# A change to a kernel

A Trainium2 kernel in Tile. Each change is traced through the code before it is run; then its result is given, and at the end why.

## The inputs

From the reference program:

~~~python
kernel_name = 'mk_decoder_preln_d2_seqx_r8_54b733'
~~~

The reference program's inputs, by name, type and shape:

~~~text
x: float32 [64, 64, 128]
ctx_1024: float32 [64, 64, 128]
mask_1x1xSxS2_bk0: bool [1, 1, 64, 64]
L0_attn_w_dw: float32 [128, 3]
L0_attn_w_pw: float32 [128, 128]
L0_attn_w_qkv: float32 [384, 128]
L0_attn_w_o: float32 [128, 128]
L0_attn_w_gate: float32 [128, 128]
L0_attn_b_gate: float32 [128]
L0_attn_ln_g: float32 [128]
L0_attn_ln_b: float32 [128]
L0_attn_w_moe_gate: float32 [4, 128]
L0_attn_w1: float32 [4, 512, 128]
L0_attn_b1: float32 [4, 512]
L0_attn_w2: float32 [4, 128, 512]
L0_attn_b2: float32 [4, 128]
L0_xattn_g1: float32 [128]
L0_xattn_b1: float32 [128]
L0_xattn_g2: float32 [128]
L0_xattn_b2: float32 [128]
L0_xattn_Wq: float32 [128, 1024]
L0_xattn_Wkv: float32 [128, 2048]
L0_xattn_Wout: float32 [1024, 128]
L0_ffn_router_w: float32 [8, 128]
L0_ffn_rg: float32 [8, 128, 512]
L0_ffn_ru: float32 [8, 128, 512]
L0_ffn_rd: float32 [8, 512, 128]
L0_ffn_sg: float32 [128, 1024]
L0_ffn_su: float32 [128, 1024]
L0_ffn_sd: float32 [1024, 128]
L1_attn_Wq: float32 [128, 128]
L1_attn_bq: float32 [128]
L1_attn_Wk: float32 [128, 128]
L1_attn_bk: float32 [128]
L1_attn_Wv: float32 [128, 128]
L1_attn_bv: float32 [128]
L1_attn_Wo: float32 [128, 128]
L1_attn_bo: float32 [128]
L1_xattn_Wq: float32 [128, 1024]
L1_xattn_Wk: float32 [128, 1024]
L1_xattn_Wv: float32 [128, 1024]
L1_xattn_Wo: float32 [1024, 128]
L1_xattn_rel_bias: float32 [16, 32]
L1_ffn_router_w: float32 [8, 128]
L1_ffn_router_b: float32 [8]
L1_ffn_expert_w: float32 [8, 128, 128]
L1_ffn_expert_b: float32 [8, 128]
~~~

## The kernel

This version passes the check below. Parts that the changes do not touch are left out, as marked.

~~~python
from contextlib import ExitStack
import concourse.bass as bass
import concourse.tile as tile
from concourse import mybir
from concourse._compat import with_exitstack
F32 = mybir.dt.float32
I32 = mybir.dt.int32
U8 = mybir.dt.uint8
AF = mybir.ActivationFunctionType
ALU = mybir.AluOpType
AX = mybir.AxisListType.X
PSUM = bass.MemoryType.PSUM
DRAM = bass.MemoryType.DRAM
P = 128
D = 128
S = 64
NB = 64
NTOK = NB * S
NG = 8
TG = 4
EPS = 1e-5
# ... lines 22 to 24 left out
E1 = 8
CAP = max(int(1.25 * NTOK / E1), 1)
NSLOT = E1 * CAP
C_ID, C_BT, C_ST, C_ONE = 0, 128, 256, 384
C_COS, C_SIN, C_CAUS, C_HM, C_BM = 512, 520, 528, 592, 608
C_REV, C_SLOT, C_TRASH, C_MHALF = 610, 618, 626, 658
C_N = 662
A_DW, A_LNG, A_LNB, A_MG, A_B1 = 0, 3, 4, 5, 9
A_PW, A_QK, A_V, A_O, A_G = 25, 153, 665, 793, 921
# ... lines 34 to 36 left out
R1_BV, R1_BO, R1_RB, R1_EB = 0, 128, 256, 264
R1_N = 1288
L_BQ, L_BK, L_RW, L_Q, L_K, L_V, L_O = 0, 1, 2, 10, 138, 266, 394
L_N = 522
@with_exitstack
def decoder(ctx: ExitStack, tc: tile.TileContext, io: dict, out: bass.AP):
    nc = tc.nc
    fixed = [False]
    def in_order(ins):
        return tc.keep_in_program_order(ins) if fixed[0] else ins
    def mm(*args, **kwargs):
# ... lines 48 to 53 stand in the diff
    def at(slot, place, f, *args):
        todo.setdefault((slot, place), []).append((f, args))
    def run_todo():
        fixed[0] = True
        for key in sorted(todo):
            for f, args in todo[key]:
                f(*args)
        fixed[0] = False
        todo.clear()
    const = ctx.enter_context(tc.tile_pool(name="const", bufs=1))
    resid = ctx.enter_context(tc.tile_pool(name="resid", bufs=1))
    dram = ctx.enter_context(tc.tile_pool(name="dram", bufs=1, space=DRAM))
    cst = const.tile([P, C_N], F32, tag="cst", name="cst")
    nc.sync.dma_start(out=cst, in_=io["cst"])
    ident = cst[:, C_ID : C_ID + P]
    ones = cst[:, C_ONE : C_ONE + P]
    ones_row = cst[0:1, C_ONE : C_ONE + P]
    x_in = io["x"].rearrange("(g i b) s d -> g (b s) i d", g=NG, i=TG)
    c_in = io["ctx"].rearrange("(g i b) s d -> g (b s) i d", g=NG, i=TG)
    o_out = out.rearrange("(g i b) s d -> g (b s) i d", g=NG, i=TG)
    xres = [resid.tile([P, TG, D], F32, tag=f"x{g}", name=f"x{g}") for g in range(NG)]
    sidx = resid.tile([P, NG * TG, 2], I32, tag="sidx", name="sidx")
    gidx = resid.tile([P, NG * TG, 2], I32, tag="gidx", name="gidx")
    wtop = resid.tile([P, NG * TG, 2], F32, tag="wtop", name="wtop")
    xg_dram = dram.tile([NSLOT, D], F32, tag="xg", name="xg_dram")
    y_dram = dram.tile([NSLOT + 1, D], F32, tag="yd", name="y_dram")
    banks = {}
    def psum_pool(stack, name, **bufs):
        assert sum(bufs.values()) == 8
        banks.update(bufs, pool=stack.enter_context(tc.tile_pool(name=name, bufs=2, space=PSUM)))
# ... lines 84 to 100 stand in the diff
        nc.vector.tensor_tensor(out=v2, in0=r, in1=r, op=ALU.mult)
# ... lines 102 to 114 stand in the diff
        return ap.unsqueeze(2).to_broadcast([ap.shape[0], ap.shape[1], n])
    def mid(ap, n):
        return ap.unsqueeze(1).to_broadcast([ap.shape[0], n, ap.shape[1]])
    def split_b(pt):
        return pt.rearrange("p i t -> p (i t)").rearrange("p (b t) -> p b t", b=8)
    def glu(dst, w_g, w_u, c, rhs, n, pool, nm):
        pg = psum("sc", [P, n], f"gg_{nm}")
        mm(pg, lhsT=w_g[:, c * P : (c + 1) * P], rhs=rhs, start=True, stop=True)
        pu = psum("mm", [P, n], f"gu_{nm}")
        mm(pu, lhsT=w_u[:, c * P : (c + 1) * P], rhs=rhs, start=True, stop=True)
        th = pool.tile([P, n], F32, tag="th", name=f"gth_{nm}")
        nc.scalar.activation(th, pg, AF.Tanh, scale=0.5)
# ... lines 127 to 144 stand in the diff
    wp1 = ctx.enter_context(tc.tile_pool(name="w1", bufs=1))
    layer0 = ctx.enter_context(ExitStack())
    wp0 = layer0.enter_context(tc.tile_pool(name="w0", bufs=1))
    pa = ExitStack()
    wpa = pa.enter_context(tc.tile_pool(name="w0a", bufs=1))
    nc.sync.dma_start(out=xres[0], in_=x_in[0])
    wa = wpa.tile([P, A_N], F32, tag="wa", name="wa")
    nc.sync.dma_start(out=wa, in_=io["wa"])
# ... lines 153 to 162 left out
    for g in range(1, NG):
        nc.sync.dma_start(out=xres[g], in_=x_in[g])
# ... lines 165 to 170 left out
    rwT = wp0.tile([P, E1], F32, tag="rwT", name="rwT")
# ... lines 172 to 178 left out
    wl = wp1.tile([P, L_N], F32, tag="wl", name="wl")
    nc.sync.dma_start(out=wl, in_=io["wl"])
    rows1 = wp1.tile([1, R1_EB], F32, tag="rows1", name="rows1")
    nc.sync.dma_start(out=rows1, in_=io["rows1"][:, 0:R1_EB])
    eb = wp1.tile([E1, D], F32, tag="eb", name="eb")
    nc.sync.dma_start(
        out=eb, in_=io["rows1"][0, R1_EB : R1_EB + E1 * D].rearrange("(e d) -> e d", d=D)
# ... lines 186 to 198 left out
    ew = wp1.tile([P, E1 * D], F32, tag="ew", name="ew")
    nc.sync.dma_start(out=ew, in_=io["ew"])
    with pa:
        psum_pool(pa, "psA", mm=2, sc=2, tp=1, av=1, ph=2)
        sm = pa.enter_context(tc.tile_pool(name="smA", bufs=2))
        fk = pa.enter_context(tc.tile_pool(name="fkA", bufs=2))
        wk = pa.enter_context(tc.tile_pool(name="wkA", bufs=2))
        big = pa.enter_context(tc.tile_pool(name="bigA", bufs=2))
        zero = big.tile([P, 512], F32, tag="hid", name="zero", bufs=3)
        nc.gpsimd.memset(zero, 0.0)
        for n in range(NSLOT // 512):
# ... lines 210 to 212 left out
        nc.sync.dma_start(out=y_dram[NSLOT : NSLOT + 1, :], in_=zero[0:1, 0:D])
        def once(shape, nm):
            return sm.tile(shape, F32, tag=nm, name=nm, bufs=1)
        bgh = once([P, 1], "bgh")
        nc.vector.tensor_scalar(bgh, bg, 0.5, None, ALU.mult)
        hm4 = once([P, 4], "hm4a")
        nc.vector.tensor_reduce(
            out=hm4, in_=cst[:, C_HM : C_HM + 16].rearrange("p (r c) -> p c r", c=4), axis=AX, op=ALU.add
        )
        bt = cst[:, C_BT : C_BT + P]
# ... lines 223 to 225 left out
        for k, col in enumerate((C_COS, C_SIN)):
            tab = once([P, 16, 8], f"tab{k}")
            nc.vector.tensor_copy(tab, mid(cst[:, col : col + 8], 16))
            pt = psum("tp", [P, P], f"rot{k}")
            nc.tensor.transpose(pt, tab.rearrange("p h d -> p (h d)"), ident)
            t = once([P, S], f"rot{k}")
            nc.vector.tensor_copy(t, pt[:, 0:S])
            rot.append(mid(t, 8))
        vz = []
        for n in range(2):
            v = big.tile([P, 8, 8, 2, 9], F32, tag=f"vz{n}", name=f"vza{n}", bufs=1)
            for u in range(2):
                for w in range(2):
                    rs = slice(S * u, S * u + S)
                    if u == w:
                        nc.gpsimd.memset(v[rs, :, :, w, 8:9], 1.0)
                    else:
                        nc.gpsimd.memset(v[rs, :, :, w, :], 0.0)
            vz.append(v)
# ... lines 245 to 247 left out
        def phi_rotated(x1T, k, nm):
            ts = []
            for w in range(2):
                pq = psum("mm", [P, 8, S], f"pq_{nm}{w}")
                col = A_QK + P * (2 * w + k)
                mm(flat(pq), lhsT=wa[:, col : col + P], rhs=flat(x1T), start=True, stop=True)
                t = wk.tile([P, 8, S], F32, tag=f"t{w}", name=f"t{w}_{nm}")
                nc.vector.tensor_tensor(out=t, in0=pq, in1=rot[w], op=ALU.mult)
                ts.append(t)
# ... lines 257 to 260 left out
            ph = fk.tile([P, 8, S], F32, tag=f"phi{k}", name=f"phi_{nm}")
            nc.vector.scalar_tensor_tensor(ph, z, 0.0, e, ALU.max, ALU.add)
            return ph
        def l0_attn(g):
            x4 = xres[g]
            mv = ln_stats(sm, x4, f"a{g}")
            r = inv_sqrt(sm, mv[:, :, 1], EPS, f"a{g}")
            h0 = fk.tile([P, TG, D], F32, tag="h0", name=f"h0_{g}")
            normalise(h0, x4, mv, r)
            pt = transpose4(h0, f"a{g}")
            hp = fk.tile([P, 8, S + 2], F32, tag="hp", name=f"hp_{g}")
            nc.gpsimd.memset(hp[:, :, 0:2], 0.0)
            nc.scalar.copy(
                hp[:, :, 2 : S + 2], split_b(pt)
            )
            y = fk.tile([P, 8, S], F32, tag="y", name=f"y_{g}")
            nc.vector.tensor_scalar(y, hp[:, :, 2 : S + 2], wa[:, A_DW + 2 : A_DW + 3], None, ALU.mult)
            for t in (1, 0):
                nc.vector.scalar_tensor_tensor(
                    y, hp[:, :, t : t + S], wa[:, A_DW + t : A_DW + t + 1], y, ALU.mult, ALU.add
# ... lines 281 to 283 left out
            x1T = fk.tile([P, 8, S], F32, tag="x1T", name=f"x1T_{g}")
# ... lines 285 to 288 left out
            qx = big.tile([P, 2, 2, 512], F32, tag="qx", name=f"qxa_{g}", bufs=1)
            for u in range(2):
                for e in range(2):
                    c = 2 * e + u
                    if u:
                        nc.vector.tensor_scalar(qx[:, u, e, :], flat(phq), hm4[:, c : c + 1], None, ALU.mult)
# ... lines 295 to 309 left out
            for u in range(2):
                rs = slice(S * u, S * u + S)
                nc.scalar.copy(v[rs, :, :, u, 0:8], pv[rs])
            yn = fk.tile([P, TG, 8, 2, 8], F32, tag="yn", name=f"yn_{g}")
            for hb in range(2):
                sT = []
                for rp in range(2):
                    psc = [psum("sc", [P, 4, 2, S], f"sc_{g}_{hb}_{rp}_{r}") for r in range(2)]
                    for n4 in range(4):
                        ts_ = slice((4 * hb + n4) * S, (4 * hb + n4 + 1) * S)
                        for r in range(2):
                            rs = slice(32 * (2 * rp + r), 32 * (2 * rp + r) + 32)
# ... lines 322 to 360 left out
            pt = transpose4(yn.rearrange("p i j u m -> p i (j u m)"), f"at{g}")
# ... lines 362 to 372 left out
            po = psum("mm", [P, 512], f"po_{g}")
# ... lines 374 to 382 left out
            mv = ln_stats(sm, x2, f"m{g}")
# ... lines 384 to 387 left out
            pt = transpose4(hn, f"m{g}")
            hT = fk.tile([P, TG, P], F32, tag="hT", name=f"hT_{g}")
# ... lines 390 to 392 left out
            pl = psum("mm", [P, TG, E0], f"pl_{g}")
# ... lines 394 to 406 left out
            pb = psum("mm", [P, TG, D], f"pb_{g}")
# ... lines 408 to 411 left out
        def l0_experts(g, hTf, gw):
            x4 = xres[g]
            for ex in range(E0):
                hid = big.tile([P, 4, 512], F32, tag="hid", name=f"hid_{g}_{ex}", bufs=3)
                for c in range(4):
                    ph = psum("ph", [P, 512], f"ph_{g}_{ex}_{c}")
                    mm(ph, lhsT=w1T[:, ex, c * P : (c + 1) * P], rhs=hTf, start=True, stop=True)
                    col = A_B1 + ex * 4 + c
# ... lines 420 to 438 left out
    with ExitStack() as pa:
        psum_pool(pa, "psX", mm=3, sc=2, tp=1, av=2)
        sm = pa.enter_context(tc.tile_pool(name="smX", bufs=2))
        io_p = pa.enter_context(tc.tile_pool(name="ioX", bufs=2))
        fk = pa.enter_context(tc.tile_pool(name="fkX", bufs=1))
        wk = pa.enter_context(tc.tile_pool(name="wkX", bufs=2))
        big = pa.enter_context(tc.tile_pool(name="bigX", bufs=1))
        wqk = big.tile([P, 16, D], F32, tag="wqk", name="wqk")
        wvo = big.tile([P, 16, D], F32, tag="wvo", name="wvo")
        def by_features(w, t, nm):
            for h in range(2):
                pt = transpose4(w[:, 512 * h : 512 * h + 512].rearrange("p (c d) -> p c d", d=P), f"w{nm}{h}")
# ... lines 451 to 460 left out
        for nm, dst, left, right in (("qk", wqk, wqT, wkT), ("vo", wvo, wvT, wout)):
# ... lines 462 to 484 left out
        def latent_rows(s):
            g, x4 = s.g, xres[s.g]
            mv = ln_stats(sm, x4, f"l{g}")
# ... lines 488 to 493 left out
        def context_rows(s):
            g = s.g
            mv = ln_stats(sm, s.cg, f"c{g}")
# ... lines 497 to 499 left out
        def keys_by_feature(s, k):
            if k:
                s.kvT = fk.tile([P, 8, 2, S], F32, tag="kvT", name=f"kvT_{s.g}", bufs=2)
            pt = transpose4(s.ll if k else s.cn, f"{'l' if k else 'c'}{s.g}")
# ... lines 504 to 510 left out
        def keys_by_row(s, h):
            if h == 0:
                s.kvN = fk.tile([P, 8, D], F32, tag="kvN", name=f"kvN_{s.g}", bufs=2)
            pt = transpose4(s.kvT[:, 4 * h : 4 * h + 4].rearrange("p b c t -> p b (c t)"), f"n{s.g}_{h}")
            nc.scalar.copy(s.kvN[:, 4 * h : 4 * h + 4, :], pt)
        def queries(s, hg, h):
# ... lines 517 to 545 left out
        def keys_first(s, b, hf):
            nm = f"{s.g}_{b}_{hf}"
            pt = transpose4(s.pr[b, hf], f"p{nm}")
            s.pT[hf] = wk.tile([P, 4, P], F32, tag="pT", name=f"pT_{nm}", bufs=2)
# ... lines 550 to 562 left out
        def output(s, i):
# ... lines 564 to 572 left out
            xt = xres[s.g][:, i, :]
            nc.vector.tensor_tensor(out=xt, in0=pz, in1=xt, op=ALU.add)
        def ffn_rows(s):
            g, x4 = s.g, xres[s.g]
            mv = ln_stats(sm, x4, f"f{g}")
            r = inv_sqrt(sm, mv[:, :, 1], EPS, f"f{g}")
            s.xf = io_p.tile([P, TG, D], F32, tag="xf", name=f"xf_{g}")
            normalise(s.xf, x4, mv, r)
            s.rr = inv_sqrt(sm, var_after(sm, mv[:, :, 1], r, f"f{g}"), EPS32, f"f2{g}")
        def ffn_features(s):
            pt = transpose4(s.xf, f"f{s.g}")
            s.xfT = fk.tile([P, TG, P], F32, tag="xfT", name=f"xfT_{s.g}", bufs=2)
            nc.scalar.copy(s.xfT, pt)
        def ffn_route(s):
            g = s.g
            ts_ = slice(TG * g, TG * g + TG)
            pl = psum("mm", [P, TG, E1], f"rl_{g}")
            for i in range(TG):
                mm(pl[:, i, :], lhsT=s.xfT[:, i, :], rhs=rwT, start=True, stop=True)
            lg = sm.tile([P, TG, E1], F32, tag="lg", name=f"lg_{g}")
            nc.vector.tensor_tensor(out=lg, in0=pl, in1=bcast(s.rr, E1), op=ALU.mult)
            e = exp_shifted(sm, lg, E1, f"f{g}")
            top = sm.tile([P, TG, 2], F32, tag="top", name=f"top_{g}")
            nc.vector.tensor_reduce(out=top[:, :, 0], in_=e, axis=AX, op=ALU.max)
            oh1 = first_max(sm, e, top[:, :, 0], E1, f"f1{g}")
            nc.vector.scalar_tensor_tensor(e, oh1, -2.0, e, ALU.mult, ALU.add)
            nc.vector.tensor_reduce(out=top[:, :, 1], in_=e, axis=AX, op=ALU.max)
            oh2 = first_max(sm, e, top[:, :, 1], E1, f"f2{g}")
            tot = sm.tile([P, TG], F32, tag="tot", name=f"tot_{g}")
            nc.vector.tensor_tensor(out=tot, in0=top[:, :, 0], in1=top[:, :, 1], op=ALU.add)
            nc.vector.reciprocal(tot, tot)
            nc.vector.tensor_scalar(tot, tot, 0.5, None, ALU.mult)
            nc.vector.tensor_tensor(out=wtop[:, ts_, :], in0=top, in1=bcast(tot, 2), op=ALU.mult)
            s.oh = (oh1, oh2)
            s.msk = sm.tile([P, TG, E1], F32, tag="msk", name=f"msk_{g}")
            nc.vector.tensor_tensor(out=s.msk, in0=oh1, in1=oh2, op=ALU.add)
            s.before = sm.tile([P, TG, E1], F32, tag="before", name=f"before_{g}")
            nc.vector.tensor_copy(s.before[:, 0, :], earlier[0])
            for i in range(TG - 1):
                nc.vector.tensor_tensor(
                    out=s.before[:, i + 1, :], in0=s.before[:, i, :], in1=s.msk[:, i, :], op=ALU.add
                )
            run = sm.tile([P, E1], F32, tag="run", name=f"run_{g}")
            nc.vector.tensor_tensor(out=run, in0=s.before[:, TG - 1, :], in1=s.msk[:, TG - 1, :], op=ALU.add)
            earlier[0] = run
        def ffn_places(s):
            g = s.g
            ts_ = slice(TG * g, TG * g + TG)
# ... lines 621 to 626 left out
            nc.vector.tensor_tensor(
                out=sl, in0=pp, in1=mid(cst[:, C_SLOT : C_SLOT + E1], TG), op=ALU.add
            )
            tr = cst[:, C_TRASH + TG * g : C_TRASH + TG * g + TG]
            nc.vector.tensor_tensor(out=sl, in0=sl, in1=bcast(tr, E1), op=ALU.subtract)
            nc.vector.tensor_tensor(out=sl, in0=sl, in1=kp, op=ALU.mult)
            for k, oh in enumerate(s.oh):
                nc.vector.tensor_tensor(out=oh, in0=oh, in1=sl, op=ALU.mult)
                si = sm.tile([P, TG], F32, tag="si", name=f"si_{g}_{k}")
                nc.vector.tensor_reduce(out=si, in_=oh, axis=AX, op=ALU.add)
                nc.vector.tensor_tensor(out=si, in0=si, in1=tr, op=ALU.add)
                nc.vector.tensor_copy(sidx[:, ts_, k], si)
                nc.vector.tensor_scalar(si, si, float(NSLOT), None, ALU.min)
                nc.vector.tensor_copy(gidx[:, ts_, k], si)
        def dispatch(s, i):
            for k in range(2):
                in_order(
                    nc.gpsimd.indirect_dma_start(
                        out=xg_dram[:, :],
                        out_offset=bass.IndirectOffsetOnAxis(ap=sidx[:, TG * s.g + i, k : k + 1], axis=0),
                        in_=s.xf[:, i, :],
                        in_offset=None,
                        bounds_check=NSLOT - 1,
                        oob_is_err=False,
                    )
                )
        def shared(s, c):
            if c % 4 == 0:
                s.hid[c // 4] = big.tile([P, 4, 512], F32, tag="hid", name=f"sh_{s.g}_{c // 4}", bufs=3)
# ... lines 656 to 662 left out
            nc.vector.scalar_tensor_tensor(th, th, 1.0, pg, ALU.add, ALU.mult)
            nc.vector.tensor_tensor(out=s.hid[c // 4][:, c % 4, :], in0=th, in1=pu, op=ALU.mult)
        def shared_out(s, i):
# ... lines 666 to 674 left out
            xt = xres[s.g][:, i, :]
            nc.vector.scalar_tensor_tensor(xt, pe, 0.5, xt, ALU.mult, ALU.add)
        (X_S0, X_Q0, X_T0, X_S1, X_G, X_T1, X_U0, X_Q1, X_U1, ONE_T, X_Z, ONE_M) = range(12)
        earlier = [run]
        for g in range(NG):
            s = Group()
# ... lines 681 to 685 left out
            at(t - 8, ONE_T, keys_by_feature, s, 1)
            at(t - 7, ONE_T, keys_by_feature, s, 0)
            at(t - 6, ONE_T, keys_by_row, s, 0)
            at(t - 5, ONE_T, keys_by_row, s, 1)
            for hg in range(2):
                for h in range(0, 16, 2):
                    at(t - 6 + 4 * hg + h // 4, X_Q1 if h % 4 else X_Q0, queries, s, hg, h)
            for b in range(8):
                for hf, (sc, tr, su_) in enumerate(((X_S0, X_T0, X_U0), (X_S1, X_T1, X_U1))):
                    at(t + b - 1, sc, scores, s, b, hf)
                    at(t + b, tr, keys_first, s, b, hf)
                    at(t + b, su_, sums, s, b, hf)
            for i in range(TG):
                at(t + 2 * i + 2, X_Z, output, s, i)
            at(t + 8, ONE_M, ffn_rows, s)
            at(t + 9, ONE_T, ffn_features, s)
            at(t + 10, ONE_M, ffn_route, s)
            at(t + 12, ONE_M, ffn_places, s)
            for i in range(TG):
                at(t + 13 + i, ONE_M, dispatch, s, i)
# ... lines 706 to 709 left out
    with ExitStack() as pb:
        psum_pool(pb, "psB", mm=2, sc=3, tp=1, av=2)
        wp = pb.enter_context(tc.tile_pool(name="wB", bufs=2))
        wk = pb.enter_context(tc.tile_pool(name="wkB", bufs=2))
        NT = CAP // P
        HC = CAP // 2
        for ex in range(E1):
            rg = wp.tile([P, 512], F32, tag="rg", name=f"rg_{ex}")
            nc.sync.dma_start(out=rg, in_=io["rg"][ex])
            ru = wp.tile([P, 512], F32, tag="ru", name=f"ru_{ex}")
            nc.scalar.dma_start(out=ru, in_=io["ru"][ex])
            rd = wp.tile([P, 4, D], F32, tag="rd", name=f"rd_{ex}")
            nc.sync.dma_start(out=rd, in_=io["rd"][ex].rearrange("(c p) h -> p c h", p=P))
            xe = wk.tile([P, NT, D], F32, tag="xe", name=f"xe_{ex}")
            rows_e = xg_dram[ex * CAP : (ex + 1) * CAP, :].rearrange("(i p) d -> p i d", p=P)
            nc.sync.dma_start(out=xe, in_=rows_e)
            xeT = wk.tile([P, NT, P], F32, tag="xeT", name=f"xeT_{ex}")
            pt = transpose4(xe, f"xe{ex}")
            nc.scalar.copy(xeT[:, 0:4, :], pt)
            pt = psum("tp", [P, P], f"pt_xe{ex}")
            nc.tensor.transpose(pt, xe[:, 4, :], ident)
            nc.scalar.copy(xeT[:, 4, :], pt)
            xeTf = xeT.rearrange("p i t -> p (i t)")
            hid = wk.tile([P, 4, CAP], F32, tag="hidB", name=f"hidB_{ex}")
            for c in range(4):
                for t in range(2):
                    ts_ = slice(t * HC, (t + 1) * HC)
                    glu(hid[:, c, ts_], rg, ru, c, xeTf[:, ts_], HC, wk, f"e{ex}_{c}_{t}")
            ye = wk.tile([P, NT, D], F32, tag="ye", name=f"ye_{ex}")
            for i in range(NT):
                py = psum("av", [P, D], f"py_{ex}_{i}")
# ... lines 741 to 748 left out
                nc.scalar.copy(ye[:, i, :], py)
            nc.scalar.dma_start(
                out=y_dram[ex * CAP : (ex + 1) * CAP, :].rearrange("(i p) d -> p i d", p=P), in_=ye
            )
    layer0.close()
    with ExitStack() as pc:
        psum_pool(pc, "psC", mm=2, sc=2, tp=1, av=2, py=1)
        sm = pc.enter_context(tc.tile_pool(name="smC", bufs=2))
        io_p = pc.enter_context(tc.tile_pool(name="ioC", bufs=2))
        fk = pc.enter_context(tc.tile_pool(name="fkC", bufs=2))
        wk = pc.enter_context(tc.tile_pool(name="wkC", bufs=2))
        big = pc.enter_context(tc.tile_pool(name="bigC", bufs=1))
        bq = wl[:, L_BQ : L_BQ + 1]
        bk = wl[:, L_BK : L_BK + 1]
        hm4 = sm.tile([P, 4], F32, tag="hm4", name="hm4", bufs=1)
        nc.vector.tensor_reduce(
            out=hm4, in_=cst[:, C_HM : C_HM + 16].rearrange("p (r c) -> p c r", c=4), axis=AX, op=ALU.add
        )
        bkm = sm.tile([P, 4], F32, tag="bkm", name="bkm", bufs=1)
        nc.vector.tensor_scalar(bkm, hm4, bk, None, ALU.mult)
        vz = []
        for n in range(2):
            v = big.tile([P, 8, 8, 2, 9], F32, tag=f"vz{n}", name=f"vz{n}")
            for u in range(2):
                for w in range(2):
                    rs = slice(S * u, S * u + S)
                    if u == w:
                        nc.gpsimd.memset(v[rs, :, :, w, 8:9], 1.0)
                    else:
                        nc.gpsimd.memset(v[rs, :, :, w, :], 0.0)
            vz.append(v)
        pbv = psum("mm", [P, P], "pbv")
        mm(pbv, lhsT=rows1[:, R1_BV : R1_BV + D], rhs=ones_row, start=True, stop=True)
        bvb = sm.tile([P, P], F32, tag="bvb", name="bvb", bufs=1)
        nc.scalar.copy(bvb, pbv)
        pbo = psum("mm", [P, D], "pbo")
        mm(pbo, lhsT=ones_row, rhs=rows1[:, R1_BO : R1_BO + D], start=True, stop=False)
        mm(pbo, lhsT=bvb, rhs=wl[:, L_O : L_O + P], start=False, stop=True)
        bob = sm.tile([P, D], F32, tag="bob", name="bob", bufs=1)
        nc.scalar.copy(bob, pbo)
# ... lines 789 to 793 left out
        pb = psum("mm", [P, 8, S], "relb")
        for k in range(S):
            for u in range(2):
                mm(
                    pb[S * u : S * u + S, :, k],
                    lhsT=onehot[:, S - 1 - k : 2 * S - 1 - k],
                    rhs=relb[:, u * 8 : u * 8 + 8],
                    start=True,
                    stop=True,
                )
        bn = big.tile([P, 8, S], F32, tag="bn", name="bn")
        nc.vector.scalar_tensor_tensor(bn, pb, 8.0, mid(mk, 8), ALU.mult, ALU.mult)
        nc.vector.tensor_scalar(mk, mk, 1.0, -NEG, ALU.subtract, ALU.mult)
        nc.vector.tensor_tensor(out=bn, in0=bn, in1=mid(mk, 8), op=ALU.add)
# ... lines 808 to 841 stand in the diff
            pr = wk.tile([P, 8, S], F32, tag="p", name=f"p_{nm}", bufs=6)
            nc.vector.tensor_tensor(
                out=pr, in0=psc.rearrange("p j k -> p (j k)").rearrange("p (a k) -> p a k", k=S), in1=bias, op=ALU.add
            )
            nmx = sm.tile([P, 8], F32, tag="nmx", name=f"nmx_{nm}", bufs=6)
            nc.vector.tensor_reduce(out=nmx, in_=pr, axis=AX, op=ALU.max, negate=True)
            nc.gpsimd.tensor_tensor(out=pr, in0=pr, in1=bcast(nmx, S), op=ALU.add)
            nc.scalar.activation(pr, pr, AF.Exp, scale=scale)
            if whole:
                rs = sm.tile([P, 8], F32, tag="rsum", name=f"rsum_{nm}", bufs=6)
                nc.vector.tensor_reduce(out=rs, in_=pr, axis=AX, op=ALU.add)
                nc.vector.reciprocal(rs, rs)
                nc.gpsimd.tensor_tensor(out=pr, in0=pr, in1=bcast(rs, S), op=ALU.mult)
            return pr
        def keys_first(pr, nm):
            pt = transpose4(pr.rearrange("p a k -> p (a k)").rearrange("p (j k) -> p j k", k=P), f"p{nm}")
# ... lines 858 to 864 stand in the diff
        def attn_features(s):
            s.hTa = by_feature(s.h, "a", s.g).rearrange("p i t -> p (i t)")
        def attn_qk(s):
            g = s.g
            pq = psum("mm", [P, 512], f"aq_{g}")
            mm(pq, lhsT=wl[:, L_Q : L_Q + P], rhs=s.hTa, start=True, stop=True)
            s.aq = fk.tile([P, 512], F32, tag="aqT", name=f"aqT_{g}")
# ... lines 872 to 878 stand in the diff
                else:
                    nc.scalar.activation(
                        s.kx[:, c, :], pk, AF.Identity, scale=hm4[:, c : c + 1], bias=bkm[:, c : c + 1]
                    )
        def attn_v(s):
            pv = psum("mm", [P, 8, 8, 8], f"av_{s.g}")
            wv = wl[:, L_V : L_V + P].rearrange("p (j u m) -> p u j m", u=2, m=8)
            for n in range(8):
# ... lines 887 to 895 left out
            for u in range(2):
                rs = slice(S * u, S * u + S)
                nc.scalar.copy(s.vz[rs, :, :, u, 0:8], pv[rs])
            s.y = fk.tile([P, TG, 8, 2, 8], F32, tag="ay", name=f"ay_{s.g}")
        def attn_scores(s, ip, rp):
            psc = [psum("sc", [P, 2, 4, S], f"asc_{s.g}_{ip}_{rp}_{r}") for r in range(2)]
            for i2 in range(2):
                for b in range(2):
                    n = 2 * (2 * ip + i2) + b
                    for r in range(2):
                        rs = slice(32 * (2 * rp + r), 32 * (2 * rp + r) + 32)
                        mm(
                            psc[r][S * b : S * b + S, i2],
                            lhsT=s.aq[rs, n * S : (n + 1) * S],
                            rhs=s.kx[rs, :, n * S : (n + 1) * S],
# ... lines 911 to 923 left out
        def attn_keys(s, ip, rp, r):
            s.apT.append(keys_first(s.apr[r], f"a{s.g}_{ip}_{rp}_{r}"))
        def attn_sums(s, ip, rp):
# ... lines 927 to 941 left out
            if rp == 1:
                rc = sm.tile([P, 2, 8, 2], F32, tag="arc", name=f"arc_{s.g}_{ip}")
                nc.vector.reciprocal(rc, py[:, :, :, :, 8])
                nc.vector.tensor_tensor(
# ... lines 946 to 948 left out
                    op=ALU.mult,
                )
        def attn_out_features(s):
            pt = transpose4(s.y.rearrange("p i j u d -> p i (j u d)"), f"ay{s.g}")
            s.yT = fk.tile([P, TG, P], F32, tag="yT", name=f"yT_{s.g}", bufs=1)
            nc.scalar.copy(s.yT, pt)
        def attn_out(s):
            po = psum("mm", [P, TG, D], f"apo_{s.g}")
            for i in range(TG):
                mm(po[:, i, :], lhsT=s.yT[:, i, :], rhs=wl[:, L_O : L_O + P], start=True, stop=True)
            nc.vector.tensor_tensor(out=xres[s.g], in0=po, in1=xres[s.g], op=ALU.add)
            s.h = ln_rows(s.g, "x")
        def cross_features(s):
            s.hTx = by_feature(s.h, "x", s.g).rearrange("p i t -> p (i t)")
        def cross_load(s):
            s.cT = io_p.tile([P, 512], F32, tag="cT", name=f"cT_{s.g}", bufs=3)
# ... lines 965 to 971 stand in the diff
                for j in range(2):
                    mm(
                        pq[:, j, :],
                        lhsT=w[:, (c + j) * P : (c + j + 1) * P],
                        rhs=src[:, 256 * hf : 256 * hf + 256],
                        start=True,
                        stop=True,
                    )
# ... lines 980 to 986 stand in the diff
                lhsT=s.cT[:, i * P : (i + 1) * P],
                rhs=xwv[:, 512 * j : 512 * j + 512],
                start=True,
                stop=True,
            )
            nc.scalar.copy(s.v[i][:, 8 * j : 8 * j + 8, :], pq)
        def cross_scores(s, i):
            qT, kT = s.proj["qT", i // 2], s.proj["kT", i // 2]
            psc = [psum("sc", [P, 4, P], f"xsc_{s.g}_{i}_{hh}") for hh in range(2)]
            for j in range(4):
                for b in range(2):
                    lo = (2 * (i % 2) + b) * S
                    for u in range(2):
                        for hh in range(2):
                            hs = slice(S * hh, S * hh + S)
                            mm(
                                psc[hh][S * u : S * u + S, j, b * S : (b + 1) * S],
                                lhsT=qT[hs, 4 * u + j, lo : lo + S],
                                rhs=kT[hs, 4 * u + j, lo : lo + S],
# ... lines 1006 to 1013 left out
        def cross_sums(s, i, hh):
            if hh == 0:
                s.pa = [psum("av", [P, 2, 2, 2, S], f"xav_{s.g}_{i}_{b}") for b in range(2)]
            for u in range(2):
                for jp in range(2):
                    for jj in range(2):
                        for b in range(2):
                            bs = slice(S * b, S * b + S)
# ... lines 1022 to 1028 left out
            if hh == 1:
                s.aoT = wk.tile([P, 8, 2, S], F32, tag="aoT", name=f"aoT_{s.g}_{i}", bufs=2)
                for b in range(2):
                    src = s.pa[b].rearrange("p u e c q -> p (u e c) q")
                    if b:
                        nc.scalar.copy(s.aoT[:, :, b, :], src)
                    else:
                        nc.vector.tensor_copy(s.aoT[:, :, b, :], src)
        def cross_out(s, i):
            x4 = xres[s.g]
            pz = psum("mm", [P, D], f"xz_{s.g}_{i}")
            for c in range(8):
                mm(
                    pz,
                    lhsT=s.aoT[:, c].rearrange("p b q -> p (b q)"),
                    rhs=xwo[:, c, :],
                    start=(c == 0),
# ... lines 1046 to 1114 stand in the diff
                at(t + j, A_T0, attn_keys, s, ip, rp, 0)
                at(t + j, A_T1, attn_keys, s, ip, rp, 1)
# ... lines 1117 to 1143 stand in the diff
    f = np.float32
    p = np.arange(P)
    c = np.zeros((P, C_N), f)
    c[:, C_ID : C_ID + P] = np.eye(P)
    same = (p[:, None] // S) == (p[None, :] // S)
    c[:, C_BT : C_BT + P] = (p[:, None] <= p[None, :]) & same
    c[:, C_ST : C_ST + P] = p[:, None] < p[None, :]
    c[:, C_ONE : C_ONE + P] = 1.0
    inv = f(1.0) / f(10000.0) ** (np.arange(0, 8, 2, dtype=f) / f(8))
    th = (p % S).astype(f)[:, None] * inv[None, :]
    c[:, C_COS : C_COS + 8] = np.repeat(np.cos(th), 2, axis=1)
# ... lines 1155 to 1159 left out
    c[:, C_REV : C_REV + 8] = 8 - np.arange(8)
    c[:, C_SLOT : C_SLOT + 8] = CAP * np.arange(8)
    c[:, C_TRASH : C_TRASH + 32] = NSLOT + P * np.arange(32)[None, :] + p[:, None]
    c[:, C_MHALF : C_MHALF + 4] = -0.5
# ... lines 1164 to 1167 left out
    oh = (np.arange(32)[:, None] == bucket[None, :]).astype(f)
    return c, oh
def kernel(**inputs):
# ... lines 1171 to 1177 left out
    cst, onehot = _constants()
# ... lines 1179 to 1181 left out
    wa = np.concatenate(
# ... lines 1183 to 1197 left out
        axis=1,
# ... lines 1199 to 1205 left out
    rows1 = np.concatenate(
        [a("L1_attn_bv"), a("L1_attn_bo"), a("L1_ffn_router_b"), a("L1_ffn_expert_b").reshape(-1)]
    )[None, :]
    wl = np.concatenate(
        [a("L1_attn_bq")[:, None], a("L1_attn_bk")[:, None], a("L1_ffn_router_w").T]
        + [a(f"L1_attn_{n}") for n in ("Wq", "Wk", "Wv", "Wo")],
        axis=1,
# ... lines 1213 to 1215 left out
    arrays = {
        "cst": cst,
# ... lines 1218 to 1224 left out
        "lnv": np.stack([a(f"L0_xattn_{n}") for n in ("g1", "b1", "g2", "b2")], axis=1),
# ... lines 1226 to 1235 left out
        "wl": wl,
        "rows1": rows1,
# ... lines 1238 to 1244 left out
        "ew": a("L1_ffn_expert_w").transpose(2, 0, 1).reshape(D, E1 * D),
# ... lines 1246 to 1248 left out
    for name, v in arrays.items():
        v = c(v)
        in_map[f"in_{name}"] = v
        io[name] = nc.dram_tensor(f"in_{name}", v.shape, mybir.dt.from_np(v.dtype), kind="ExternalInput").ap()
# ... lines 1253 to 1257 left out
~~~

## The check

Each version is built for the chip and then run in the instruction-level simulator with its race detector on. The run must end, and the outputs must be finite and agree with the reference within bounds. A version can fail by a data race, a semaphore race, a deadlock, NaN or inf, wrong values, a read of memory that it has not written, or a refusal by the build. The simulator fills memory that was never written with NaN and refuses most reads of bytes that still belong to an earlier tile. Tile gives a tile its slot at its first write; tiles of one tag take their slots in the order in which the code first writes them, while other ready work may be reordered; a deadlock over slots is found when the kernel is built. The race detector takes semaphore waits and drains, with what follows from them, as order. Queue order serves between TensorE's matmuls and transposes, except in the row-tile case below; on another engine it does not order a compute instruction's write after an earlier compute instruction's read, whatever the distance. It also counts as data races, when nothing orders them, two engines on one PSUM bank and 32-partition quadrant, reads included; two matmuls from different row tiles of one tiling mode into one bank and quadrant; and two Pool instructions in which different Q7 cores both read or both write the same 16 partitions, the cores being counted from each operand's start partition. A wait on an engine's compute instruction covers its earlier compute instructions. Most reads of SBUF or PSUM bytes last written under another tensor's name are refused, padding included.

## Change 1, to the kernel above

~~~diff
--- before.py
+++ after.py
@@ -48,6 +48,9 @@
         return in_order(nc.tensor.matmul(*args, **kwargs))
     def transpose(*args):
         return in_order(nc.tensor.transpose(*args))
+    def behind_all(engine):
+        last = next(i for i in reversed(nc.cur_bb.bb.instructions) if i.engine == engine)
+        return tc.issue_after(last)
     class Group:
         pass
     todo = {}
@@ -84,17 +87,19 @@
     def psum(tag, shape, name):
         return banks["pool"].tile(shape, F32, tag=tag, name=name, bufs=banks[tag])
     def ln_stats(pool, src, nm):
+        n = src.shape[1]
         st = pool.tile([P, TG, 6], F32, tag="st", name=f"st_{nm}")
-        mv = pool.tile([P, TG, 2], F32, tag="mv", name=f"mv_{nm}", bufs=4)
-        for i in range(TG):
+        mv = pool.tile([P, TG, 2], F32, tag="mv", name=f"mv_{nm}", bufs=4)[:, 0:n]
+        for i in range(n):
             nc.vector.bn_stats(out=st[:, i, :], in_=src[:, i, :])
             nc.vector.bn_aggr(out=mv[:, i, :], in_=st[:, i, :])
         return mv
     def inv_sqrt(pool, v, eps, nm):
-        ve = pool.tile([P, TG], F32, tag="ve", name=f"ve_{nm}")
+        n = v.shape[1]
+        ve = pool.tile([P, TG], F32, tag="ve", name=f"ve_{nm}")[:, 0:n]
         nc.vector.tensor_scalar(ve, v, eps, None, ALU.add)
-        r = pool.tile([P, TG], F32, tag="rs", name=f"rs_{nm}", bufs=6)
-        nc.gpsimd.tensor_tensor(out=r, in0=ve, in1=cst[:, C_MHALF : C_MHALF + TG], op=ALU.pow)
+        r = pool.tile([P, TG], F32, tag="rs", name=f"rs_{nm}", bufs=6)[:, 0:n]
+        nc.gpsimd.tensor_tensor(out=r, in0=ve, in1=cst[:, C_MHALF : C_MHALF + n], op=ALU.pow)
         return r
     def var_after(pool, v, r, nm):
         v2 = pool.tile([P, TG], F32, tag="v2", name=f"v2_{nm}")
@@ -102,13 +107,14 @@
         nc.vector.tensor_tensor(out=v2, in0=v2, in1=v, op=ALU.mult)
         return v2
     def normalise(dst, src, mv, r):
-        for i in range(TG):
+        for i in range(src.shape[1]):
             nc.vector.tensor_scalar(
                 dst[:, i, :], src[:, i, :], mv[:, i, 0:1], r[:, i : i + 1], ALU.subtract, ALU.mult
             )
     def transpose4(src, nm):
-        pt = psum("tp", [P, TG, P], f"pt_{nm}")
-        for i in range(TG):
+        n = min(src.shape[1], TG)
+        pt = psum("tp", [P, TG, P], f"pt_{nm}")[:, 0:n]
+        for i in range(n):
             transpose(pt[:, i, :], src[:, i, :], ident)
         return pt
     def bcast(ap, n):
@@ -127,18 +133,20 @@
         nc.vector.scalar_tensor_tensor(th, th, 1.0, pg, ALU.add, ALU.mult)
         nc.vector.tensor_tensor(out=dst, in0=th, in1=pu, op=ALU.mult)
     def first_max(pool, e, mx, n, nm):
-        eq = pool.tile([P, TG, n], F32, tag="fm_eq", name=f"eq_{nm}")
+        t = e.shape[1]
+        eq = pool.tile([P, TG, n], F32, tag="fm_eq", name=f"eq_{nm}")[:, 0:t]
         nc.vector.tensor_tensor(out=eq, in0=e, in1=bcast(mx, n), op=ALU.is_equal)
-        nc.vector.tensor_tensor(out=eq, in0=eq, in1=mid(cst[:, C_REV : C_REV + n], TG), op=ALU.mult)
-        m2 = pool.tile([P, TG], F32, tag="fm_m2", name=f"m2_{nm}")
+        nc.vector.tensor_tensor(out=eq, in0=eq, in1=mid(cst[:, C_REV : C_REV + n], t), op=ALU.mult)
+        m2 = pool.tile([P, TG], F32, tag="fm_m2", name=f"m2_{nm}")[:, 0:t]
         nc.vector.tensor_reduce(out=m2, in_=eq, axis=AX, op=ALU.max)
-        oh = pool.tile([P, TG, n], F32, tag="fm_oh", name=f"oh_{nm}", bufs=4)
+        oh = pool.tile([P, TG, n], F32, tag="fm_oh", name=f"oh_{nm}", bufs=4)[:, 0:t]
         nc.vector.tensor_tensor(out=oh, in0=eq, in1=bcast(m2, n), op=ALU.is_equal)
         return oh
     def exp_shifted(pool, lg, n, nm):
-        mx = pool.tile([P, TG], F32, tag="es_mx", name=f"mx_{nm}")
+        t = lg.shape[1]
+        mx = pool.tile([P, TG], F32, tag="es_mx", name=f"mx_{nm}")[:, 0:t]
         nc.vector.tensor_reduce(out=mx, in_=lg, axis=AX, op=ALU.max)
-        e = pool.tile([P, TG, n], F32, tag="es_e", name=f"e_{nm}")
+        e = pool.tile([P, TG, n], F32, tag="es_e", name=f"e_{nm}")[:, 0:t]
         nc.vector.tensor_tensor(out=e, in0=lg, in1=bcast(mx, n), op=ALU.subtract)
         nc.scalar.activation(e, e, AF.Exp)
         return e
@@ -808,34 +816,34 @@
         caus = mid(cst[:, C_CAUS : C_CAUS + S], 8)
         def fetch(s, i):
             s.yk[i] = []
-            for k in range(2):
-                yk = io_p.tile([P, D], F32, tag="yk", name=f"yk_{s.g}_{i}_{k}", bufs=12)
-                ins = nc.gpsimd.indirect_dma_start(
-                    out=yk,
-                    out_offset=None,
-                    in_=y_dram[:, :],
-                    in_offset=bass.IndirectOffsetOnAxis(ap=gidx[:, TG * s.g + i, k : k + 1], axis=0),
-                    bounds_check=NSLOT,
-                    oob_is_err=False,
-                )
-                in_order(ins)
-                s.yk[i].append(yk)
+            with behind_all(mybir.EngineType.Pool):
+                for k in range(2):
+                    yk = io_p.tile([P, D], F32, tag="yk", name=f"yk_{s.g}_{i}_{k}", bufs=10)
+                    nc.gpsimd.indirect_dma_start(
+                        out=yk,
+                        out_offset=None,
+                        in_=y_dram[:, :],
+                        in_offset=bass.IndirectOffsetOnAxis(ap=gidx[:, TG * s.g + i, k : k + 1], axis=0),
+                        bounds_check=NSLOT,
+                        oob_is_err=False,
+                    )
+                    s.yk[i].append(yk)
         def combine(s, i):
             x4 = xres[s.g]
             for k in range(2):
                 nc.vector.scalar_tensor_tensor(
                     x4[:, i, :], s.yk[i][k], wtop[:, TG * s.g + i, k : k + 1], x4[:, i, :], ALU.mult, ALU.add
                 )
-        def ln_rows(g, nm):
-            x4 = xres[g]
-            mv = ln_stats(sm, x4, f"{nm}{g}")
-            r = inv_sqrt(sm, mv[:, :, 1], EPS, f"{nm}{g}")
-            h = fk.tile([P, TG, D], F32, tag=f"h{nm}", name=f"h_{nm}{g}", bufs=1)
+        def ln_rows(g, nm, i=0, n=TG):
+            x4 = xres[g][:, i : i + n, :]
+            mv = ln_stats(sm, x4, f"{nm}{g}{i}")
+            r = inv_sqrt(sm, mv[:, :, 1], EPS, f"{nm}{g}{i}")
+            h = fk.tile([P, TG, D], F32, tag=f"h{nm}", name=f"h_{nm}{g}{i}", bufs=1)[:, 0:n]
             normalise(h, x4, mv, r)
             return h
-        def by_feature(h, nm, g):
-            pt = transpose4(h, f"{nm}{g}")
-            hT = fk.tile([P, TG, P], F32, tag=f"hT{nm}", name=f"hT_{nm}{g}")
+        def by_feature(h, nm, g, i=0):
+            pt = transpose4(h, f"{nm}{g}{i}")
+            hT = fk.tile([P, TG, P], F32, tag=f"hT{nm}", name=f"hT_{nm}{g}{i}")[:, 0 : h.shape[1]]
             nc.scalar.copy(hT, pt)
             return hT
         def soft(psc, bias, scale, nm, whole=False):
@@ -858,7 +866,10 @@
             pT = wk.tile([P, 4, P], F32, tag="pT", name=f"pT_{nm}", bufs=4)
             nc.scalar.copy(pT, pt)
             return pT
-        (A_SC, X_V0, X_T0, X_V1, X_T1, X_SC, X_A0, X_A1, ONE_T, PR_0, ONE_M, F_0, A_T0, X_O, F_1, A_T1, PR_1, A_AV) = range(18)
+        (
+            A_SC, X_V0, X_T0, X_V1, X_T1, PR_0, X_A0, X_A1, X_SC, ONE_T,
+            F_0, A_T0, X_O, ONE_M, F_1, A_T1, PR_1, A_AV, ONE_T2,
+        ) = range(19)
         def attn_rows(s):
             s.h = ln_rows(s.g, "a")
             nc.gpsimd.tensor_tensor(out=xres[s.g], in0=xres[s.g], in1=mid(bob, TG), op=ALU.add)
@@ -872,7 +883,7 @@
             nc.scalar.activation(s.aq, pq, AF.Identity, scale=1.0, bias=bq)
             pk = psum("mm", [P, 512], f"ak_{g}")
             mm(pk, lhsT=wl[:, L_K : L_K + P], rhs=s.hTa, start=True, stop=True)
-            s.kx = big.tile([P, 4, 512], F32, tag="kx", name=f"kx_{g}", bufs=2)
+            s.kx = big.tile([P, 4, 512], F32, tag="kx", name=f"kx_{g}", bufs=1)
             for c in range(4):
                 if c == 3:
                     nc.vector.tensor_scalar(s.kx[:, c, :], pk, bk, hm4[:, c : c + 1], ALU.add, ALU.mult)
@@ -965,7 +976,9 @@
             nc.sync.dma_start(out=s.cT, in_=io["ctxT"][:, s.g * 512 : (s.g + 1) * 512])
         def project(s, nm, hf, c4):
             if c4 == 0:
-                s.proj[nm, hf] = big.tile([P, 8, 256], F32, tag=nm, name=f"{nm}_{s.g}_{hf}", bufs=2)
+                s.proj[nm, hf] = big.tile(
+                    [P, 8, 256], F32, tag=nm, name=f"{nm}_{s.g}_{hf}", bufs=4 if nm == "kT" else 2
+                )
             w, src = (xwk, s.cT) if nm == "kT" else (xwq, s.hTx)
             for c in (4 * c4, 4 * c4 + 2):
                 pq = psum("mm", [P, 2, 256], f"x{nm}_{s.g}_{hf}_{c}")
@@ -980,7 +993,7 @@
                 nc.scalar.copy(s.proj[nm, hf][:, c : c + 2, :], pq)
         def cross_v(s, i, j):
             if j == 0:
-                s.v[i] = big.tile([P, 16, S], F32, tag="v", name=f"v_{s.g}_{i}", bufs=2)
+                s.v[i] = big.tile([P, 16, S], F32, tag="v", name=f"v_{s.g}_{i}", bufs=5)
             pq = psum("mm", [P, 8, S], f"xv_{s.g}_{i}_{j}")
             mm(
                 pq.rearrange("p h d -> p (h d)"),
@@ -1046,69 +1059,65 @@
                     stop=(c == 7),
                 )
             nc.vector.tensor_tensor(out=x4[:, i, :], in0=pz, in1=x4[:, i, :], op=ALU.add)
-            if i == TG - 1:
-                s.h = ln_rows(s.g, "e")
-        def ffn_features(s):
-            s.hTe = by_feature(s.h, "e", s.g)
-        def ffn_route(s):
-            g, hT = s.g, s.hTe
-            pl = psum("mm", [P, TG, E1], f"el_{g}")
-            mm(pl, lhsT=ones_row, rhs=mid(rows1[:, R1_RB : R1_RB + E1], TG), start=True, stop=False)
-            for i in range(TG):
-                mm(pl[:, i, :], lhsT=hT[:, i, :], rhs=wl[:, L_RW : L_RW + E1], start=False, stop=(i == TG - 1))
+        def ffn_rows(f):
+            f.h = ln_rows(f.g, "e", f.i, f.n)
+        def ffn_features(f):
+            f.hTe = by_feature(f.h, "e", f.g, f.i)
+        def ffn_route(f):
+            g, hT, n = f"{f.g}{f.i}", f.hTe, f.n
+            pl = psum("mm", [P, TG, E1], f"el_{g}")[:, 0:n]
+            mm(pl, lhsT=ones_row, rhs=mid(rows1[:, R1_RB : R1_RB + E1], n), start=True, stop=False)
+            for i in range(n):
+                mm(pl[:, i, :], lhsT=hT[:, i, :], rhs=wl[:, L_RW : L_RW + E1], start=False, stop=(i == n - 1))
             e = exp_shifted(sm, pl, E1, f"e{g}")
-            top = sm.tile([P, TG], F32, tag="etop", name=f"etop_{g}")
+            top = sm.tile([P, TG], F32, tag="etop", name=f"etop_{g}")[:, 0:n]
             nc.vector.tensor_reduce(out=top, in_=e, axis=AX, op=ALU.max)
             oh = first_max(sm, e, top, E1, f"e{g}")
-            tot = sm.tile([P, TG], F32, tag="etot", name=f"etot_{g}")
+            tot = sm.tile([P, TG], F32, tag="etot", name=f"etot_{g}")[:, 0:n]
             nc.vector.tensor_reduce(out=tot, in_=e, axis=AX, op=ALU.add)
             nc.vector.reciprocal(tot, tot)
             nc.vector.tensor_tensor(out=tot, in0=tot, in1=top, op=ALU.mult)
             nc.vector.tensor_tensor(out=oh, in0=oh, in1=bcast(tot, E1), op=ALU.mult)
-            s.oh = oh
-        def ffn_shares(s):
-            po = psum("tp", [E1, TG, P], f"oht_{s.g}")
-            for i in range(TG):
-                transpose(po[:, i, :], s.oh[:, i, :], ident)
-            s.ohT = sm.tile([E1, TG, P], F32, tag="ohT", name=f"ohT_{s.g}")
-            nc.scalar.copy(s.ohT, po)
-        def ffn_bias(s):
-            pb = psum("mm", [P, TG, D], f"eb_{s.g}")
-            for i in range(TG):
-                mm(pb[:, i, :], lhsT=s.ohT[:, i, :], rhs=eb, start=True, stop=True)
-            nc.vector.tensor_tensor(out=xres[s.g], in0=pb, in1=xres[s.g], op=ALU.add)
-        def ffn_experts(s, i, j):
-            x4 = xres[s.g]
-            pe = psum("av", [P, 4, D], f"ey_{s.g}_{i}_{j}")
+            f.oh = oh
+        def ffn_shares(f):
+            po = psum("tp", [E1, TG, P], f"oht_{f.g}_{f.i}")[:, 0 : f.n]
+            for i in range(f.n):
+                transpose(po[:, i, :], f.oh[:, i, :], ident)
+            f.ohT = sm.tile([E1, TG, P], F32, tag="ohT", name=f"ohT_{f.g}_{f.i}")[:, 0 : f.n]
+            nc.scalar.copy(f.ohT, po)
+        def ffn_bias(f):
+            pb = psum("mm", [P, TG, D], f"eb_{f.g}_{f.i}")[:, 0 : f.n]
+            for i in range(f.n):
+                mm(pb[:, i, :], lhsT=f.ohT[:, i, :], rhs=eb, start=True, stop=True)
+            x4 = xres[f.g][:, f.i : f.i + f.n, :]
+            nc.vector.tensor_tensor(out=x4, in0=pb, in1=x4, op=ALU.add)
+        def ffn_experts(f, i, j):
+            xt = xres[f.g][:, f.i + i, :]
+            pe = psum("av", [P, 4, D], f"ey_{f.g}_{f.i}_{i}_{j}")
             mm(
                 pe.rearrange("p e d -> p (e d)"),
-                lhsT=s.hTe[:, i, :],
+                lhsT=f.hTe[:, i, :],
                 rhs=ew[:, 512 * j : 512 * j + 512],
                 start=True,
                 stop=True,
             )
             for ex in range(4):
-                nc.vector.scalar_tensor_tensor(
-                    x4[:, i, :],
-                    pe[:, ex, :],
-                    s.oh[:, i, 4 * j + ex : 4 * j + ex + 1],
-                    x4[:, i, :],
-                    ALU.mult,
-                    ALU.add,
-                )
-            if i == TG - 1 and j == 1:
-                nc.sync.dma_start(out=o_out[s.g], in_=x4)
+                col = 4 * j + ex
+                nc.vector.scalar_tensor_tensor(xt, pe[:, ex, :], f.oh[:, i, col : col + 1], xt, ALU.mult, ALU.add)
+            if i == f.n - 1 and j == 1:
+                ts_ = slice(f.i, f.i + f.n)
+                nc.sync.dma_start(out=o_out[f.g][:, ts_, :], in_=xres[f.g][:, ts_, :])
         for g in range(NG):
             s = Group()
             s.g, s.proj, s.v, s.xpr, s.xpT, s.yk = g, {}, {}, {}, {}, {}
             t = TG * g
             for i in range(TG):
-                at(t - 7 + i, PR_1, fetch, s, i)
-                at(t - 6 + i, A_AV, combine, s, i)
-            at(t - 2, A_AV, attn_rows, s)
-            at(t - 1, ONE_T, attn_features, s)
-            at(t - 1, F_0, attn_qk, s)
-            at(t - 1, A_T1, attn_v, s)
+                at(t - 8 + i, PR_1, fetch, s, i)
+                at(t - 7 + i, A_AV, combine, s, i)
+            at(t - 3, A_AV, attn_rows, s)
+            at(t - 2, ONE_T2, attn_features, s)
+            at(t - 1, ONE_M, attn_qk, s)
+            at(t - 1, PR_1 + 0.5, attn_v, s)
             for j in range(4):
                 ip, rp = j // 2, j % 2
                 at(t + j, A_SC, attn_scores, s, ip, rp)
@@ -1117,27 +1126,52 @@
                 at(t + j, A_AV, attn_sums, s, ip, rp)
             at(t + 4, ONE_T, attn_out_features, s)
             at(t + 4, ONE_M, attn_out, s)
-            at(t + 2, A_SC, cross_load, s)
             at(t + 5, ONE_T, cross_features, s)
-            for k, (nm, hf) in enumerate((("kT", 0), ("qT", 0), ("kT", 1), ("qT", 1))):
-                for c4, place in enumerate((PR_0, PR_1)):
-                    at(t + 4 + k, place, project, s, nm, hf, c4)
+            if g == 0:
+                at(-9, A_SC, cross_load, s)
+                keys = [(-1, PR_0), (-1, PR_1), (0, PR_0), (0, PR_1)]
+            elif g == 1:
+                at(-4, A_SC, cross_load, s)
+                keys = [(1, PR_0), (1, PR_1), (2, PR_0), (2, PR_1)]
+            else:
+                at(t + 1, A_SC, cross_load, s)
+                keys = [(t + 4, PR_0), (t + 4, PR_1), (t + 5, PR_0), (t + 6, PR_1)]
+            queries = [(t + 5, PR_1), (t + 6, PR_0), (t + 7, PR_0), (t + 7, PR_1)]
+            for nm, places in (("kT", keys), ("qT", queries)):
+                for k, (slot, place) in enumerate(places):
+                    at(slot, place, project, s, nm, k // 2, k % 2)
             for i in range(TG):
-                at(t + 6 + i, X_V0, cross_v, s, i, 0)
-                at(t + 6 + i, X_V1, cross_v, s, i, 1)
+                tv = i if g == 0 else t + 6 + i
+                at(tv, X_V0, cross_v, s, i, 0)
+                at(tv, X_V1, cross_v, s, i, 1)
                 at(t + 6 + i, X_SC, cross_scores, s, i)
                 at(t + 7 + i, X_T0, cross_keys, s, i, 0)
                 at(t + 7 + i, X_T1, cross_keys, s, i, 1)
                 at(t + 7 + i, X_A0, cross_sums, s, i, 0)
                 at(t + 7 + i, X_A1, cross_sums, s, i, 1)
                 at(t + 7 + i, X_O, cross_out, s, i)
-            at(t + 11, ONE_T, ffn_features, s)
-            at(t + 11, ONE_M, ffn_route, s)
-            at(t + 12, ONE_T, ffn_shares, s)
-            at(t + 12, ONE_M, ffn_bias, s)
-            for i in range(TG):
-                at(t + 12 + i, F_0, ffn_experts, s, i, 0)
-                at(t + 12 + i, F_1, ffn_experts, s, i, 1)
+            if g < NG - 1:
+                f = Group()
+                f.g, f.i, f.n = g, 0, TG
+                at(t + 10, X_O, ffn_rows, f)
+                at(t + 11, ONE_T, ffn_features, f)
+                at(t + 11, ONE_M, ffn_route, f)
+                at(t + 11, ONE_T2, ffn_shares, f)
+                at(t + 12, ONE_M, ffn_bias, f)
+                for i in range(TG):
+                    at(t + 12 + i, F_0, ffn_experts, f, i, 0)
+                    at(t + 12 + i, F_1, ffn_experts, f, i, 1)
+            else:
+                for i in range(TG):
+                    f = Group()
+                    f.g, f.i, f.n = g, i, 1
+                    at(t + 7 + i, X_O, ffn_rows, f)
+                    at(t + 8 + i, ONE_T, ffn_features, f)
+                    at(t + 8 + i, ONE_M, ffn_route, f)
+                    at(t + 8 + i, ONE_T2, ffn_shares, f)
+                    at(t + 9 + i, A_SC, ffn_bias, f)
+                    at(t + 9 + i, F_0, ffn_experts, f, 0, 0)
+                    at(t + 9 + i, F_1, ffn_experts, f, 0, 1)
         run_todo()
 def _constants():
     import numpy as np
~~~

### Trace

1. The hunks in order.
   - `behind_all` is new. It finds the last Pool instruction and returns `tc.issue_after(last)`.
   - `ln_stats`, `inv_sqrt`, `normalise`, `transpose4`, `first_max` and `exp_shifted` now size themselves from the operand. The full [P, TG, ...] tiles keep their tags and are sliced to n.
   - `fetch`: tag `yk` goes from 12 to 10 slots, and the in-order mark is replaced by `behind_all`.
   - `ln_rows` and `by_feature` take a row-tile start i (and, in `ln_rows`, a count). Tags `h{nm}` (1 slot) and `hT{nm}` (pool default) stay.
   - The place enumeration is reordered and gains ONE_T2.
   - `kx` goes from 2 slots to 1, `kT` from 2 to 4, and `v` from 2 to 5.
   - The feed-forward functions work on a group `f` with g, i and n. The last g is split into four groups with n = 1.
   - The timetable changes for fetch, combine, attention, `cross_load`, keys, queries, `cross_v` and the feed-forward.

2. Place numbers: A_SC 0, X_V0 1, X_T0 2, X_V1 3, X_T1 4, PR_0 5, X_A0 6, X_A1 7, X_SC 8, ONE_T 9, F_0 10, A_T0 11, X_O 12, ONE_M 13, F_1 14, A_T1 15, PR_1 16, A_AV 17, ONE_T2 18. The value `PR_1 + 0.5` sorts between 16 and 17. `run_todo` sets `fixed[0] = True`, so every `mm` and `transpose` inside it goes through `tc.keep_in_program_order`. The order of these TensorE instructions is therefore the sorted (slot, place) order.

3. Are sliced operands legal and written? `ln_stats` with n = 1 writes `mv[:, 0]`, and `inv_sqrt` reads only v of length n. `cst[:, C_MHALF : C_MHALF + n]` lies inside the loaded constants. Readers use the same slices, so no unwritten column is read. `var_after` is not called from phase C in the printed lines.

4. Fetch. For g = 0, fetches run at slots -8 to -5, place 16, and combines at -7 to -4, place 17. Two row tiles are pending at most, which is 4 `yk` tiles against 10. `last` exists because Pool memsets precede it. The gathers depend on `gidx` and `y_dram` through Tile's own tracking. `attn_rows` at t-3 follows the last combine at t-4. These places hold.

5. Attention. `kx` is allocated at (t-1, 13) and last read at (t+3, 0). The next group allocates it at (t+3, 13), after that read, so one slot is enough. `hTa` is made at (t-2, 18) and used at (t-1, 13) and (t-1, 16.5).

6. Keys, queries and values.
   - `kT`: g = 0 writes at slots -1 and 0, g = 1 at 1 and 2. That is four tiles before the first read at slot 6. g = 2 allocates at 12 and 13, when both g = 0 tiles (last read at 9) and the first half of g = 1 (last read at 11) are done.
   - `qT`: the first half is complete at (t+6, 5), before `cross_scores` at (t+6, 8). The next group's first half starts at (t+9, 16), after earlier reads.
   - `v`: g = 0 holds four from slots 0 to 3 and frees them at 7 to 10. g = 1 starts at slot 10, place 1, where five slots hold.
   - `cT`: loads for g = 0, 1, 2 are at -9, -4 and 9. The load for g = 3 at 13 reuses the tile of g = 0, whose last use is slot 3. That also closes.

7. Space. The new slots add 16 KiB of `kT` and 12 KiB of `v`; `kx` gives back 8 KiB and `yk` 1 KiB. Printed tiles with assumed 4 KiB cross weights come to about 210,000 bytes against about 208 KiB. Lines 186 to 198 and 789 to 793 are left out, so the exact total cannot be formed. It stays a risk rather than a finding.

8. The feed-forward for the last group, with `he` (1 slot). `ffn_rows` for g = 7, i = 0 is at (35, 12), and the transposes of g = 6 read `he` at (35, 9). For i = 1 it is at (36, 12), after i = 0's transpose at (36, 9). This tag holds.

9. `hTe`: is the default slot count enough? `hT = fk.tile([P, TG, P], F32, tag=f"hT{nm}", ...)` has no `bufs`, and `fkC` has `bufs=2`. Readers are `ffn_route` and every `ffn_experts`.
   - g = 5 (t = 20): made at (31, 9), last read at (35, 14).
   - g = 6 (t = 24): made at (35, 9), last read `at(t + 12 + i, F_1, ...)` with i = 3, at (39, 14).
   - g = 7, i = 0 (t = 28): made at (36, 9), taking the slot g = 5 left. Route is at (36, 13), experts at (37, 10) and (37, 14).
   - g = 7, i = 1: transposed at (37, 9). Its `nc.scalar.copy(hT, pt)` needs a third slot, because g = 6 holds one until (39, 14) and i = 0 holds the other until (37, 14).

10. Can that copy simply be late? Its next reader is `ffn_route` for i = 1, `at(t + 8 + i, ONE_M, ...)`, at (37, 13). Its line `mm(pl[:, i, :], lhsT=hT[:, i, :], ...)` needs the copy's data. The read that frees the nearer slot is i = 0's `ffn_experts` with j = 1, `at(t + 9 + i, F_1, ...)`, at (37, 14). Both are `mm` calls kept in program order, and 13 comes before 14. So the route matmul waits for the copy, the copy for a slot, the slot for the (37, 14) matmul, and that matmul for the route matmul ahead of it. The other slot is freed still later, at (39, 14). The ring is closed, and reordering on ScalarE or VectorE does not open it.

11. Would ordinary groups meet the same ring? For g = 6 the copy at (35, 9) needs one slot beside g = 5's, and g = 4's was freed at (31, 14). Two are enough there. Only the split last group, which spaces `hTe` tiles one slot apart while g = 6 is still live, asks for three.

12. Other split tags: `fm_oh` has 4 slots. g = 6 holds one, and i = 0 and i = 1 one each, so it holds. `ohT` has 2 and is read by the bias at slot 37, place 0 for i = 0, before i = 1's shares at (37, 18). PSUM `tp` is held by the stuck copy as well, but that only follows from the ring.

13. Weighing: the ring over `hTe` is certain from printed lines and is found while the kernel is built. The space sum is a lesser possibility that could refuse the build instead. The forecast is a slot deadlock at the `hTe` copy of g = 7, i = 1.

Verdict before the run: it deadlocks (chance of passing: 6 in 100).

### Result

The version deadlocked.

~~~text
DeadlockException: Deadlock detected!
Tile hT_e71_19799 (needed by I-19800, InstTensorCopy from kernel.py::847) is waiting for a slot of tag 'hTe' of pool 'fkC' (bufs=2); all of that tag's slots are held by hT_e60_19427, hT_e70_19616.
If the tiles on a line above must be live at the same time, raise bufs= for their tag or give some of them another tag.
  line 1288, in kernel: with tile.TileContext(nc) as tc:
~~~

## Trying a fix

Steps 9 and 10 found this fault: `hT_e71` is the `hTe` copy of g = 7, i = 1, and `hT_e60` and `hT_e70` hold both slots of `fkC`. The repair supplies a third slot for `hTe`; `hTa` can return its second.

~~~diff
--- before.py
+++ after.py
@@ -844,5 +844,7 @@
         def by_feature(h, nm, g, i=0):
             pt = transpose4(h, f"{nm}{g}{i}")
-            hT = fk.tile([P, TG, P], F32, tag=f"hT{nm}", name=f"hT_{nm}{g}{i}")[:, 0 : h.shape[1]]
+            hT = fk.tile(
+                [P, TG, P], F32, tag=f"hT{nm}", name=f"hT_{nm}{g}{i}", bufs={"a": 1, "x": 2, "e": 3}[nm]
+            )[:, 0 : h.shape[1]]
             nc.scalar.copy(hT, pt)
             return hT
~~~

With three slots, i = 1 copies beside g = 6 and i = 0; i = 2 takes the slot freed at (37, 14), i = 3 the one freed at (38, 14). One `hTa` slot serves: its last read at (t-1, 16.5) precedes the next copy at (t+2, 18). The space total is unchanged. A race hidden by the deadlock remains the risk; passing is more likely. Chance of passing: 77 in 100.

The patched version passed the check.

The pass confirms that a third `hTe` slot cures the deadlock, and that one `hTa` slot builds; the patched version was not run on a chip. The last `hTa` read, in `attn_v`, likely stands in left-out lines. The patch gives up holding two groups' `hTa` tiles at once. The run did not test the `hTa` cut alone. The two slots that were held are those of tag `hTe`; the other tags of `fkC` have their own. A third `hTe` slot is not the only possible repair: a tag of their own for the split pieces, not tried here, would be another.

## Why change 1 failed

The deciding rule is Tile's, and the message repeats it: tiles of one tag share its `bufs` slots, so a tag needs as many slots as it has tiles that must be live together. In the version before the change every group was whole and `hTe` tiles came four slots apart, so each was released before the next but one was written.

On a chip. The build stops while the instructions are being ordered, so no program exists and nothing reaches a chip.

The trace in hindsight. The forecast was right, and steps 9 and 10 decided it, with the same waiter and holders as the message.

Step 7 rested on left-out lines: "about 210,000 bytes" has assumed weights and no printed sum. The patched version moves one 2,048-byte slot from `hTa` to `hTe`, so its pass shows that the total fits as it was; it does not show how much room is left. Step 5's use of `hTa` in `attn_v` also stands in left-out lines.

The patched version keeps the other changes, so the slot counts of `kx`, `kT`, `v`, `yk` and `fm_oh` are settled for this check.

To carry over. When one group of a timetable is split into smaller pieces, count for each shared tag the tiles live at every turn, the previous whole group's included, and where they outnumber the slots check whether the instruction that frees a slot is kept behind one that waits for the tile that needs it.
